# Cross-attention in raw Bass: scores moved from one head ahead to two, with a new fill schedule, K and Q of pair 1 projected a batch early, the context halves joined in place, and residual loads reordered

A Trainium2 kernel in raw Bass, reviewed for correctness before it was run.

## The reference

~~~python
import numpy as np
import jax
import jax.numpy as jnp
def _softmax(x, axis=-1):
    return jax.nn.softmax(x, axis=axis)
def _gelu(x):
    return jax.nn.gelu(x, approximate=True)
def _silu(x):
    return jax.nn.silu(x)
def _sigmoid(x):
    return jax.nn.sigmoid(x)
def _layernorm(x, axis=-1, eps=1e-05):
    m = jnp.mean(x, axis=axis, keepdims=True)
    v = jnp.var(x, axis=axis, keepdims=True)
    return (x - m) / jnp.sqrt(v + eps)
def _scatter_add(tgt, idx, src, axis=0):
    return tgt.at[idx].add(src)
def _segment_sum(src, seg, n):
    return jax.ops.segment_sum(src, seg, n)
kernel_name = 'mk_xattn_seq_d1_seqx_r2_822750'
def setup_inputs(seed: int=0):
    np.random.seed(seed)
    _w = jnp.asarray
    def _rec_inputs():
        import jax
        import jax.numpy as jnp
        _rk = jax.random.key(seed)
        x = -0.0002928 + 1 * jax.random.normal(jax.random.fold_in(_rk, 1), (16, 512, 512), jnp.float32)
        _lenS = 512 - jax.random.randint(jax.random.fold_in(_rk, 7), (16,), 0, max(1, 512 // 4) + 1, jnp.int32)
        _lenS2 = 512 - jax.random.randint(jax.random.fold_in(_rk, 8), (16,), 0, max(1, 512 // 4) + 1, jnp.int32)
        _ctx_1024P = jax.random.normal(jax.random.fold_in(_rk, 11), (16, 16, 512), jnp.float32)
        _ctx_1024c = jax.random.dirichlet(jax.random.fold_in(_rk, 511), 0.3 * jnp.ones((16,), jnp.float32), (16, 512))
        _ctx_1024t = jnp.einsum('bsk,bkd->bsd', _ctx_1024c, _ctx_1024P)
        _ctx_1024t = _ctx_1024t * jax.lax.rsqrt(jnp.mean(jnp.square(_ctx_1024t)) + 1e-12) * 0.953939
        ctx_1024 = -1.39393e-06 + 0.999914 * (_ctx_1024t + 0.3 * jax.random.normal(jax.random.fold_in(_rk, 611), (16, 512, 512), jnp.float32))
        _validS = jnp.arange(512)[None, :] < _lenS[:, None]
        _validS2 = jnp.arange(512)[None, :] < _lenS2[:, None]
        _causal = jnp.tril(jnp.ones((512, 512), dtype=bool))
        mask_Bx1xSxS2_fk1 = jnp.where(jnp.broadcast_to(_validS2[:, None, None, :], (16, 1, 512, 512)), 1.0, 0.0).astype(jnp.float32)
        return (x, ctx_1024, mask_Bx1xSxS2_fk1)
    x, ctx_1024, mask_Bx1xSxS2_fk1 = _rec_inputs()
    def _L0_xattn_setup():
        import jax, jax.numpy as jnp
        import numpy as np
        B, S, D = (2, 1024, 512)
        H, DH = (16, 64)
        LN_EPS = 1e-05
        key = jax.random.key(seed)
        ks = jax.random.split(key, 12)
        scale = 1.0 / np.sqrt(D)
        inp = {'q': jax.random.normal(ks[0], (B, S, D), jnp.float32), 'k': jax.random.normal(ks[1], (B, S, D), jnp.float32), 'v': jax.random.normal(ks[2], (B, S, D), jnp.float32), 'mask': (jax.random.uniform(ks[3], (B, 1, S, S)) < 0.9).astype(jnp.float32), 'Wq': jax.random.normal(ks[4], (D, H * DH), jnp.float32) * scale, 'bq': jnp.zeros((H * DH,), jnp.float32), 'Wk': jax.random.normal(ks[5], (D, H * DH), jnp.float32) * scale, 'bk': jnp.zeros((H * DH,), jnp.float32), 'Wv': jax.random.normal(ks[6], (D, H * DH), jnp.float32) * scale, 'bv': jnp.zeros((H * DH,), jnp.float32), 'Wo': jax.random.normal(ks[7], (H * DH, D), jnp.float32) * scale, 'bo': jnp.zeros((D,), jnp.float32), 'gamma': jnp.ones((D,), jnp.float32), 'beta': jnp.zeros((D,), jnp.float32)}
        return inp
    _L0_xattn_all = _L0_xattn_setup()
    _L0_xattn_in = {k: v for k, v in _L0_xattn_all.items() if k in ('Wq', 'bq', 'Wk', 'bk', 'Wv', 'bv', 'Wo', 'bo', 'gamma', 'beta')}
    del _L0_xattn_all
    return {'x': x, 'ctx_1024': ctx_1024, 'mask_Bx1xSxS2_fk1': mask_Bx1xSxS2_fk1, 'L0_xattn_Wq': _L0_xattn_in['Wq'], 'L0_xattn_bq': _L0_xattn_in['bq'], 'L0_xattn_Wk': _L0_xattn_in['Wk'], 'L0_xattn_bk': _L0_xattn_in['bk'], 'L0_xattn_Wv': _L0_xattn_in['Wv'], 'L0_xattn_bv': _L0_xattn_in['bv'], 'L0_xattn_Wo': _L0_xattn_in['Wo'], 'L0_xattn_bo': _L0_xattn_in['bo'], 'L0_xattn_gamma': _L0_xattn_in['gamma'], 'L0_xattn_beta': _L0_xattn_in['beta']}
def reference(x, ctx_1024, mask_Bx1xSxS2_fk1, L0_xattn_Wq, L0_xattn_bq, L0_xattn_Wk, L0_xattn_bk, L0_xattn_Wv, L0_xattn_bv, L0_xattn_Wo, L0_xattn_bo, L0_xattn_gamma, L0_xattn_beta):
    import jax
    import jax.numpy as jnp
    def _L0_xattn_ref(q, k, v, mask, Wq, bq, Wk, bk, Wv, bv, Wo, bo, gamma, beta):
        import jax, jax.numpy as jnp
        import numpy as np
        B, S, D = (2, 1024, 512)
        H, DH = (16, 64)
        LN_EPS = 1e-05
        b, s, _ = q.shape
        Q = (q @ Wq + bq).reshape(b, s, H, DH).transpose(0, 2, 1, 3)
        K = (k @ Wk + bk).reshape(b, s, H, DH).transpose(0, 2, 1, 3)
        V = (v @ Wv + bv).reshape(b, s, H, DH).transpose(0, 2, 1, 3)
        scores = jnp.einsum('bhqd,bhkd->bhqk', Q, K) / jnp.sqrt(jnp.float32(DH))
        scores = scores * mask
        attn = jax.nn.softmax(scores, axis=-1)
        ctx = jnp.einsum('bhqk,bhkd->bhqd', attn, V)
        ctx = ctx.transpose(0, 2, 1, 3).reshape(b, s, H * DH)
        out = ctx @ Wo + bo
        x = q + out
        mu = jnp.mean(x, axis=-1, keepdims=True)
        var = jnp.var(x, axis=-1, keepdims=True)
        return (x - mu) * jax.lax.rsqrt(var + LN_EPS) * gamma + beta
    x = _L0_xattn_ref(x, ctx_1024, ctx_1024, mask_Bx1xSxS2_fk1, L0_xattn_Wq, L0_xattn_bq, L0_xattn_Wk, L0_xattn_bk, L0_xattn_Wv, L0_xattn_bv, L0_xattn_Wo, L0_xattn_bo, L0_xattn_gamma, L0_xattn_beta)
    return x
_drawn_inputs = setup_inputs
def setup_inputs(seed=0):
    import zlib
    import numpy as np
    out = dict(_drawn_inputs(seed))
    spreads = {'L0_xattn_bq': (0.0, 0.35),
     'L0_xattn_bk': (0.0, 2.0),
     'L0_xattn_bv': (0.0, 0.1),
     'L0_xattn_bo': (0.0, 0.1),
     'L0_xattn_gamma': (1.0, 0.2),
     'L0_xattn_beta': (0.0, 0.1)}
    factors = {}
    for name, (base, spread) in spreads.items():
        noise = np.random.default_rng([zlib.crc32(name.encode()), seed]).standard_normal(out[name].shape)
        drawn = base * np.exp(spread * noise) if base else spread * noise
        out[name] = jnp.asarray(drawn.astype(out[name].dtype))
    for name, factor in factors.items():
        out[name] = (out[name] * factor).astype(out[name].dtype)
    return out
~~~

## The kernel before

This version passed the check below.

~~~python
from contextlib import ExitStack
import concourse.bass as bass
from concourse import mybir
F32 = mybir.dt.float32
F32R = mybir.dt.float32r
ALU = mybir.AluOpType
ACT = mybir.ActivationFunctionType
P = 128
B, S, D = 16, 512, 512
H, DH = 16, 64
GROUPS = 2
GH = H // GROUPS
GW = GH * DH
PAIRS = GH // 2
QT, KT, DT = S // P, S // P, D // P
SCORE_SCALE = 1.0 / 8.0
LN_EPS = 1e-05
RAW_SLOTS = 4
NX = QT + KT
NSTAGED = NX + KT
DMA = 16
SCORE_BANKS, PT_BANKS, FREE_STAGES = 2, 2, 2
CTX_BANKS = 1
FILL_SCHEDULE = [
    (0, 0, "K", 1), (0, 2, "Q", 1), (0, 4, "B", 0), (0, 5, "B", 1), (0, 6, "B", 2), (0, 7, "B", 3),
    (1, 2, "K", 2), (1, 5, "Q", 2),
    (2, 5, "K", 3), (3, 2, "Q", 3),
    (3, 4, "X", 0), (3, 5, "X", 1), (3, 6, "X", 2), (3, 7, "X", 3),
    (4, 0, "X", 4), (4, 1, "X", 5), (4, 2, "X", 6), (4, 3, "X", 7),
    (4, 6, "K", 0),
    (5, 0, "A", 0), (5, 2, "A", 1), (5, 4, "A", 2), (5, 5, "A", 3),
    (6, 2, "Q", 0),
    (7, 4, "V", 0), (7, 5, "V", 1), (7, 6, "V", 2), (7, 7, "V", 3),
]
FILL_BANKS = 3
FILL_BANK = {(kind, k): n % FILL_BANKS for n, (_, _, kind, k) in enumerate(FILL_SCHEDULE)}
def fills(slot, step, first, last):
    for s, t, kind, k in FILL_SCHEDULE:
        if (s, t) != (slot, step):
            continue
        ahead = kind in "XV" or (kind in "KQ" and k == 0)
        if (kind == "B" and first) or (ahead and last):
            continue
        yield kind, k
def fill_step(kind, k):
    return next((s, t) for s, t, kd, i in FILL_SCHEDULE if (kd, i) == (kind, k))
def cross_attention(nc, x, c, mask, wq, bq, wk, bk, wv, bv, wo, bo, gamma, beta, out):
    ctx = ExitStack()
    with ctx:
        def sb(name, shape, dt=F32):
            return ctx.enter_context(nc.sbuf_tensor(name, shape, dt))
        def ps(name, shape):
            return ctx.enter_context(nc.psum_tensor(name, shape, F32))
        def sem(name):
            return ctx.enter_context(nc.semaphore(name))
        partial = nc.dram_tensor("partial", (B, S, D), F32, kind="Internal").ap()
        w_hi = {w: sb(f"w{w}_hi", [P, DT, GW], F32R) for w in "qkv"}
        w_lo = {w: sb(f"w{w}_lo", [P, DT, GW], F32R) for w in "qkv"}
        w_hi["o"] = sb("wo_hi", [P, PAIRS, D], F32R)
        w_lo["o"] = sb("wo_lo", [P, PAIRS, D], F32R)
        xT = {t: (sb(f"{t}T_hi", [P, DT, S], F32R), sb(f"{t}T_lo", [P, DT, S], F32R)) for t in "cx"}
        q_stack = sb("q_stack", [P, 2, 2, S], F32R)
        k_twice = sb("k_twice", [P, 2, 2, 2, S], F32R)
        v_sb = sb("v_sb", [P, KT, 2 * GW], F32R)
        mask_sb = sb("mask_sb", [P, QT, S])
        acc = sb("acc", [P, QT, D])
        raw = sb("raw", [P, RAW_SLOTS, D])
        stage = sb("stage", [P, 2, S])
        probs = sb("probs", [P, 2, QT, S])
        pT_hi = sb("pT_hi", [P, KT, S], F32R)
        pT_lo = sb("pT_lo", [P, KT, S], F32R)
        ctxT_hi = sb("ctxT_hi", [P, 2, S], F32R)
        ctxT_lo = sb("ctxT_lo", [P, 2, S], F32R)
        crossed = sb("crossed", [P, S])
        ctxT = sb("ctxT", [P, S])
        gamma_b, beta_b, bo_b = sb("gamma_b", [P, D]), sb("beta_b", [P, D]), sb("bo_b", [P, D])
        ident = sb("ident", [P, P])
        bias_col = {n: sb(f"b{n}_col", [P, GROUPS * PAIRS]) for n in "qkv"}
        row_max, neg_max = sb("row_max", [P, 2, QT]), sb("neg_max", [P, 2, QT])
        row_sum, inv_sum = sb("row_sum", [P, 2, QT]), sb("inv_sum", [P, 2, QT])
        stats, moments = sb("stats", [P, QT, 6]), sb("moments", [P, QT, 2])
        eps4, half4 = sb("eps4", [P, QT]), sb("half4", [P, QT])
        var_eps, rstd = sb("var_eps", [P, QT]), sb("rstd", [P, QT])
        score_ps = ps("score_ps", [P, SCORE_BANKS, S])
        pT_ps = ps("pT_ps", [P, PT_BANKS, S])
        ctx_ps = ps("ctx_ps", [P, S])
        fill_ps = ps("fill_ps", [P, FILL_BANKS, S])
        consts_in = sem("consts_in")
        consts_set = sem("consts_set")
        w_in = {w: sem(f"w_in_{w}") for w in "qkvo"}
        w_hi_done = sem("w_hi_done")
        w_split = sem("w_split")
        raw_in = [sem(f"raw_in{r}") for r in range(RAW_SLOTS)]
        mask_in = [sem(f"mask_in{q}") for q in range(QT)]
        acc_in = [sem(f"acc_in{q}") for q in range(QT)]
        stored = [sem(f"stored{q}") for q in range(QT)]
        x_ready = sem("x_ready")
        v_ready = sem("v_ready")
        staged = sem("staged")
        stage_hi = sem("stage_hi")
        stage_split = sem("stage_split")
        qk_ready = sem("qk_ready")
        qk_hi = sem("qk_hi")
        qk_lo = sem("qk_lo")
        k_dup = [[sem(f"k_dup{i}{a}") for a in "ab"] for i in range(2)]
        s_ready = sem("s_ready")
        masked = sem("masked")
        max_negated = sem("max_negated")
        exp_done = sem("exp_done")
        sum_inverted = sem("sum_inverted")
        p_ready = sem("p_ready")
        t_ready = sem("t_ready")
        pT_hi_done = sem("pT_hi_done")
        pT_split = sem("pT_split")
        pv_ready = sem("pv_ready")
        ctx_crossed = sem("ctx_crossed")
        ctx_added = sem("ctx_added")
        ctx_hi_done = sem("ctx_hi_done")
        ctx_split = sem("ctx_split")
        out_ready = sem("out_ready")
        acc_added = sem("acc_added")
        bo_added = sem("bo_added")
        stats_done = sem("stats_done")
        moments_done = sem("moments_done")
        eps_added = sem("eps_added")
        rstd_done = sem("rstd_done")
        centered = sem("centered")
        normed = sem("normed")
        waits_passed = sem("waits_passed")
        def staged_no(n, kind, k):
            return n * NSTAGED + (k if kind == "X" else NX + k) + 1
        def qk_no(n, kind, p):
            return n * 2 * PAIRS + 2 * p + (kind == "Q") + 1
        def out_no(n, kind, q):
            return n * 2 * QT + (q if kind == "A" else QT + q) + 1
        def fill_read(n, kind, k):
            if kind in "XV":
                return staged, staged_no(n, kind, k)
            if kind in "KQ":
                return qk_lo, qk_no(n, kind, k)
            return acc_added, out_no(n, kind, k)
        def batch_of(it, slot, kind, k):
            if kind == "B":
                return it - 1
            return it + 1 if kind in "XV" or (kind in "KQ" and k == 0) else it
        def batches(eng, prologue, body, epilogue):
            for g in range(GROUPS):
                prologue(g)
                body(g, 0, True, False)
                with eng.Fori(1, B - 1) as b:
                    body(g, b, False, False)
                body(g, B - 1, False, True)
                epilogue(g)
        def wait_alone(eng, semaphore, value):
            eng.wait_ge(semaphore, value)
            if not isinstance(value, int):
                eng.sem_inc(waits_passed, 1)
        def head_at(it, slot, last):
            if slot + 1 < GH:
                return it, slot + 1
            return (None, None) if last else (it + 1, 0)
        def v_part(tile, lo):
            view = v_sb[:, tile, :].rearrange("p (j a e) -> p j a e", a=4, e=DH)
            return view[:, :, 1:3, :] if lo else view[:, :, 0:4:3, :]
        block = ctx.enter_context(nc.Block())
        @block.sync
        def _(sp):
            for n, vec in (("q", bq), ("k", bk), ("v", bv)):
                with nc.allow_non_contiguous_dma(reason="once, 1024 values to columns"):
                    sp.dma_start(bias_col[n][:, :], vec.rearrange("(j p) -> p j", p=P)).then_inc(consts_in, DMA)
            for dst, vec in ((gamma_b, gamma), (beta_b, beta), (bo_b, bo)):
                sp.dma_start(dst[:, :], vec.partition_broadcast(P)).then_inc(consts_in, DMA)
            def load_raw(n, b, j):
                if isinstance(n, int) and n * NX + j < RAW_SLOTS:
                    pass
                else:
                    sp.wait_ge(x_ready, n * NX + j - RAW_SLOTS + 1)
                src, t = (c, j) if j < KT else (x, j - KT)
                sp.dma_start(raw[:, j % RAW_SLOTS, :], src[b, t * P:(t + 1) * P, :]).then_inc(
                    raw_in[j % RAW_SLOTS], DMA)
            def load_mask(n, b, q):
                if not (isinstance(n, int) and n == 0):
                    sp.wait_ge(masked, (n * GH - 1) * QT + q + 1 + SCORE_BANKS)
                sp.dma_start(mask_sb[:, q, :], mask[b, 0, q * P:(q + 1) * P, :]).then_inc(mask_in[q], DMA)
            def load_acc(g, it, b, q, first):
                if not (isinstance(it, int) and it == 0):
                    sp.wait_ge(stored[q], it * DMA)
                src = (x, partial)[g]
                sp.dma_start(acc[:, q, :], src[b, q * P:(q + 1) * P, :]).then_inc(acc_in[q], DMA)
            def store(g, it, b, q):
                if g == 0:
                    sp.wait_ge(acc_added, out_no(it, "B", q))
                else:
                    sp.wait_ge(normed, (it - B) * QT + q + 1)
                dst = (partial, out)[g]
                sp.dma_start(dst[b, q * P:(q + 1) * P, :], acc[:, q, :]).then_inc(stored[q], DMA)
            def prologue(g):
                if g:
                    sp.wait_ge(out_ready, out_no(g * B - 1, "B", QT - 1))
                cols = slice(g * GW, (g + 1) * GW)
                for i, (w, mat) in enumerate((("q", wq), ("k", wk), ("v", wv), ("o", wo))):
                    if i >= 2:
                        sp.wait_ge(w_split, 4 * g + i - 1)
                    src = mat[cols, :].rearrange("(j p) n -> p j n", p=P) if w == "o" else \
                        mat[:, cols].rearrange("(j p) n -> p j n", p=P)
                    sp.dma_start(probs[:, i % 2, :, :], src).then_inc(w_in[w], DMA)
                    if i < 2:
                        for j in range(4 * i, 4 * i + 4):
                            if i == 0:
                                load_raw(g * B, 0, j)
                for j in range(RAW_SLOTS, NX):
                    load_raw(g * B, 0, j)
                for q in range(QT):
                    load_mask(g * B, 0, q)
            def body(g, b, first, last):
                it = b + g * B
                if not last:
                    for j in range(RAW_SLOTS):
                        load_raw(it + 1, b + 1, j)
                for q in range(QT):
                    if not first:
                        store(g, it - 1, b - 1, q)
                for q in range(QT):
                    load_acc(g, it, b, q, first)
                if not last:
                    for j in range(RAW_SLOTS, NX):
                        load_raw(it + 1, b + 1, j)
                    for q in range(QT):
                        load_mask(it + 1, b + 1, q)
            def epilogue(g):
                for q in range(QT):
                    store(g, g * B + B - 1, B - 1, q)
            batches(sp, prologue, body, epilogue)
            for q in range(QT):
                sp.wait_ge(stored[q], GROUPS * B * DMA)
        @block.tensor
        def _(pe):
            def three_products(bank, lhs, rhs, tiles, more=None):
                todo = [(a, r, t) for t in tiles for a, r in ((0, 0), (1, 0), (0, 1))]
                for n, (a, r, t) in enumerate(todo):
                    mm = nc.tensor.matmul(bank, lhs(a, t), rhs(r, t), start=(n == 0), stop=(n == len(todo) - 1))
                return mm
            def fill(n, kind, k, free):
                if free is not None:
                    pe.wait_ge(*free)
                bank = fill_ps[:, FILL_BANK[kind, k], :]
                if kind == "X":
                    pe.wait_ge(raw_in[k % RAW_SLOTS], (n * (NX // RAW_SLOTS) + k // RAW_SLOTS + 1) * DMA)
                    for t in range(DT):
                        mm = nc.tensor.transpose(bank[:, t * P:(t + 1) * P], raw[:, k % RAW_SLOTS, t * P:(t + 1) * P],
                                                 ident[:, :])
                    mm.then_inc(x_ready, 1)
                elif kind in "KQ":
                    if k == 0:
                        pe.wait_ge(stage_split, staged_no(n, "X", NX - 1 if kind == "Q" else KT - 1) + FREE_STAGES)
                    w = kind.lower()
                    act = xT["x" if kind == "Q" else "c"]
                    three_products(bank, lambda a, t: (w_hi, w_lo)[a][w][:, t, k * P:(k + 1) * P],
                                   lambda r, t: act[r][:, t, :], range(DT)).then_inc(qk_ready, 1)
                elif kind == "V":
                    three_products(bank, lambda a, t: xT["c"][a][:, t, k * P:(k + 1) * P],
                                   lambda r, t: (w_hi, w_lo)[r]["v"][:, t, :], range(DT)).then_inc(v_ready, 1)
                else:
                    pair0 = 0 if kind == "A" else 2
                    if k == 0:
                        pe.wait_ge(ctx_split, n * PAIRS + pair0 + 2)
                    three_products(bank, lambda a, t: (ctxT_hi, ctxT_lo)[a][:, t % 2, k * P:(k + 1) * P],
                                   lambda r, t: (w_hi, w_lo)[r]["o"][:, t, :], (pair0, pair0 + 1)).then_inc(out_ready, 1)
            def scores(n, h, q):
                par, ab = (h // 2) % 2, h % 2
                if q == 0:
                    pe.wait_ge(qk_lo, qk_no(n, "Q", h // 2))
                    pe.wait_ge(k_dup[par][ab], (n * 2 + h // 4 + 1) * DMA)
                pe.wait_ge(masked, (n * GH + h) * QT + q + 1)
                bank = score_ps[:, q % SCORE_BANKS, :]
                qs = q_stack[:, par, ab, q * P:(q + 1) * P]
                nc.tensor.matmul(bank, qs, k_twice[:, par, ab, 0, :], start=True, stop=False)
                nc.tensor.matmul(bank, qs, k_twice[:, par, ab, 1, :], start=False, stop=True).then_inc(s_ready, 1)
            def transposes(it, h, t):
                if t == 0:
                    pe.wait_ge(p_ready, (it * GH + h + 1) * QT)
                pe.wait_ge(pT_split, (it * GH + h) * KT + t + 1)
                for q in range(QT):
                    mm = nc.tensor.transpose(pT_ps[:, t % PT_BANKS, q * P:(q + 1) * P],
                                             probs[:, h % 2, q, t * P:(t + 1) * P], ident[:, :])
                mm.then_inc(t_ready, 1)
            def values(it, h, t):
                if h == 0 and t == 0:
                    pe.wait_ge(stage_split, staged_no(it, "V", KT - 1) + FREE_STAGES)
                if t == 0:
                    pe.wait_ge(ctx_added, it * GH + h + 1)
                pe.wait_ge(pT_split, (it * GH + h) * KT + t + 1 + PT_BANKS)
                v = v_sb[:, t, h * P:(h + 1) * P]
                nc.tensor.matmul(ctx_ps[:, :], v, pT_hi[:, t, :], start=(t == 0), stop=False)
                mm = nc.tensor.matmul(ctx_ps[:, :], v, pT_lo[:, t, :], start=False, stop=(t == KT - 1))
                if t == KT - 1:
                    mm.then_inc(pv_ready, 1)
            def prologue(g):
                n = g * B
                if g == 0:
                    pe.wait_ge(consts_set, 4)
                users = {}
                for kind, k in [("X", j) for j in range(NX)] + [("K", 0), ("Q", 0)] + [("V", t) for t in range(KT)]:
                    bank = FILL_BANK[kind, k]
                    free = users.get(bank)
                    if free is None and g:
                        free = (acc_added, out_no(n - 1, "B", QT - 1))
                    if kind == "K":
                        pe.wait_ge(w_split, 4 * g + 4)
                    fill(n, kind, k, free)
                    users[bank] = fill_read(n, kind, k)
                for q in range(QT):
                    if n == 0 and q < SCORE_BANKS:
                        pe.wait_ge(masked, q + 1)
                    scores(n, 0, q)
            def body(g, b, first, last):
                it = b + g * B
                users = {FILL_BANK["V", t]: fill_read(it, "V", t) for t in range(KT)}
                for slot in range(GH):
                    for step in range(8):
                        if step < 4:
                            transposes(it, slot, step)
                            n, h = head_at(it, slot, last)
                            if n is not None:
                                scores(n, h, step)
                        else:
                            values(it, slot, step - 4)
                        for kind, k in fills(slot, step, first, last):
                            n = batch_of(it, slot, kind, k)
                            bank = FILL_BANK[kind, k]
                            fill(n, kind, k, users[bank])
                            users[bank] = fill_read(n, kind, k)
            def epilogue(g):
                it = g * B + B - 1
                users = {FILL_BANK["A", q]: fill_read(it, "A", q) for q in range(QT)}
                for q in range(QT):
                    bank = FILL_BANK["B", q]
                    fill(it, "B", q, users[bank])
                    users[bank] = fill_read(it, "B", q)
            batches(pe, prologue, body, epilogue)
        @block.scalar
        def _(act):
            def evacuate(n, kind, k):
                bank = fill_ps[:, FILL_BANK[kind, k], :]
                if kind in "XV":
                    i = staged_no(n, kind, k)
                    act.wait_ge(*((x_ready, n * NX + k + 1) if kind == "X" else (v_ready, n * KT + k + 1)))
                    act.wait_ge(stage_split, i)
                    slot = (k if kind == "X" else NX + k) % 2
                    nc.scalar.activation(stage[:, slot, :], bank, ACT.Copy).then_inc(staged, 1)
                elif kind in "KQ":
                    act.wait_ge(qk_ready, qk_no(n, kind, k))
                    for ab, part in ((0, slice(0, DH)), (1, slice(DH, P))):
                        dst = k_twice[part, k % 2, ab, 0, :] if kind == "K" else q_stack[part, k % 2, ab, :]
                        last = nc.scalar.activation(dst, bank[part, :], ACT.Identity,
                                                    bias=bias_of(kind, n, k)[part, :])
                    last.then_inc(qk_hi, 1)
            group = [0]
            def bias_of(kind, n, k):
                col = group[0] * PAIRS + k
                return bias_col[kind.lower()][:, col:col + 1]
            def duplicate_keys(n, p):
                act.wait_ge(qk_lo, qk_no(n, "K", p))
                for ab, (a, z) in ((0, (slice(0, DH), slice(DH, P))), (1, (slice(DH, P), slice(0, DH)))):
                    act.dma_start(k_twice[z, p % 2, ab, :, :].bitcast(F32),
                                  k_twice[a, p % 2, ab, :, :].bitcast(F32)).then_inc(k_dup[p % 2][ab], DMA)
            def exponentials(n, h, half):
                act.wait_ge(max_negated, (n * GH + h) * 2 + half + 1)
                for q in (2 * half, 2 * half + 1):
                    nc.scalar.activation(probs[:, h % 2, q, :], probs[:, h % 2, q, :], ACT.Exp,
                                         bias=neg_max[:, h % 2, q:q + 1],
                                         accum_out=row_sum[:, h % 2, q:q + 1]).then_inc(exp_done, 1)
            def transposed_hi(it, h, t):
                act.wait_ge(t_ready, (it * GH + h) * KT + t + 1)
                nc.scalar.activation(pT_hi[:, t, :], pT_ps[:, t % PT_BANKS, :], ACT.Copy).then_inc(pT_hi_done, 1)
            def cross(it, h):
                act.wait_ge(pv_ready, it * GH + h + 1)
                dst, src = (slice(0, DH), slice(DH, P)) if h % 2 == 0 else (slice(DH, P), slice(0, DH))
                nc.scalar.activation(crossed[dst, :], ctx_ps[src, :], ACT.Copy).then_inc(ctx_crossed, 1)
            def prologue(g):
                group[0] = g
                if g == 0:
                    act.wait_ge(consts_in, 6 * DMA)
                n = g * B
                for i, w in enumerate("qkvo"):
                    act.wait_ge(w_in[w], (g + 1) * DMA)
                    nc.scalar.activation(w_hi[w][:, :, :], probs[:, i % 2, :, :], ACT.Copy).then_inc(w_hi_done, 1)
                for j in range(NX):
                    evacuate(n, "X", j)
                evacuate(n, "K", 0)
                duplicate_keys(n, 0)
                evacuate(n, "Q", 0)
                for t in range(KT):
                    evacuate(n, "V", t)
                exponentials(n, 0, 0)
                exponentials(n, 0, 1)
            def body(g, b, first, last):
                it = b + g * B
                for slot in range(GH):
                    n, h = head_at(it, slot, last)
                    for step in range(8):
                        if step < 4:
                            transposed_hi(it, slot, step)
                        if step == 0 and slot > 0:
                            cross(it, slot - 1)
                        if n is not None and step in (3, 5):
                            exponentials(n, h, (step - 3) // 2)
                        for kind, k in fills(slot, step, first, last):
                            evacuate(batch_of(it, slot, kind, k), kind, k)
                            if kind == "K":
                                duplicate_keys(batch_of(it, slot, kind, k), k)
                cross(it, GH - 1)
            batches(act, prologue, body, lambda g: None)
        @block.vector
        def _(dve):
            nc.vector.sem_inc(masked, SCORE_BANKS)
            nc.vector.sem_inc(pT_split, PT_BANKS)
            nc.vector.sem_inc(ctx_added, CTX_BANKS)
            group = [0]
            def mask_and_max(n, h, q):
                if h == 0:
                    dve.wait_ge(mask_in[q], (n + 1) * DMA)
                wait_alone(dve, s_ready, (n * GH + h) * QT + q + 1)
                nc.vector.tensor_tensor_reduce(
                    out=probs[:, h % 2, q, :], in0=score_ps[:, q % SCORE_BANKS, :], in1=mask_sb[:, q, :],
                    scale=SCORE_SCALE, scalar=-3.0e38, op0=ALU.mult, op1=ALU.max,
                    accum_out=row_max[:, h % 2, q:q + 1]).then_inc(masked, 1)
            def invert_sums(n, h, half):
                dve.wait_ge(exp_done, (n * GH + h) * QT + 2 * half + 2)
                cols = slice(2 * half, 2 * half + 2)
                nc.vector.reciprocal(inv_sum[:, h % 2, cols], row_sum[:, h % 2, cols]).then_inc(sum_inverted, 1)
            def transposed_lo(it, h, t):
                dve.wait_ge(pT_hi_done, (it * GH + h) * KT + t + 1)
                nc.vector.tensor_tensor(pT_lo[:, t, :], pT_ps[:, t % PT_BANKS, :], pT_hi[:, t, :],
                                        ALU.subtract).then_inc(pT_split, 1)
            def add_context(it, h):
                dve.wait_ge(ctx_crossed, it * GH + h + 1)
                if h % 2 == 0 and not (isinstance(it, int) and it == 0 and h == 0):
                    dve.wait_ge(ctx_split, it * PAIRS + h // 2)
                part = slice(0, DH) if h % 2 == 0 else slice(DH, P)
                col = group[0] * PAIRS + h // 2
                nc.vector.scalar_tensor_tensor(
                    out=ctxT[part, :], in0=ctx_ps[part, :], scalar=bias_col["v"][part, col:col + 1],
                    in1=crossed[part, :], op0=ALU.add, op1=ALU.add).then_inc(ctx_added, 1)
            def evacuate(n, kind, k):
                bank = fill_ps[:, FILL_BANK[kind, k], :]
                if kind in "KQ":
                    dve.wait_ge(qk_hi, qk_no(n, kind, k))
                    col = group[0] * PAIRS + k
                    for ab, part, other in ((0, slice(0, DH), slice(DH, P)), (1, slice(DH, P), slice(0, DH))):
                        hi = k_twice[part, k % 2, ab, 0, :] if kind == "K" else q_stack[part, k % 2, ab, :]
                        lo = k_twice[part, k % 2, ab, 1, :] if kind == "K" else q_stack[other, k % 2, ab, :]
                        last = nc.vector.scalar_tensor_tensor(
                            out=lo, in0=bank[part, :], scalar=bias_col[kind.lower()][part, col:col + 1], in1=hi,
                            op0=ALU.add, op1=ALU.subtract)
                    last.then_inc(qk_lo, 1)
                elif kind in "AB":
                    dve.wait_ge(out_ready, out_no(n, kind, k))
                    if kind == "A":
                        dve.wait_ge(acc_in[k], (n + 1) * DMA)
                        if group[0] == 0:
                            dve.wait_ge(bo_added, n * QT + k + 1)
                    else:
                        dve.wait_ge(acc_added, out_no(n, "A", k))
                    nc.vector.tensor_tensor(acc[:, k, :], bank, acc[:, k, :], ALU.add).then_inc(acc_added, 1)
            def layer_norm(it, slot, step):
                n = it - B
                if slot == 1 and step < 4:
                    dve.wait_ge(acc_added, out_no(it, "B", step))
                    nc.vector.bn_stats(stats[:, step, :], acc[:, step, :]).then_inc(stats_done, 1)
                elif slot == 1:
                    q = step - 4
                    wait_alone(dve, stats_done, n * QT + q + 1)
                    nc.vector.bn_aggr(moments[:, q, :], stats[:, q, :]).then_inc(moments_done, 1)
                elif slot == 2 and step < 4:
                    dve.wait_ge(moments_done, (n + 1) * QT)
                    nc.vector.scalar_tensor_tensor(
                        out=acc[:, step, :], in0=acc[:, step, :], scalar=moments[:, step, 0:1], in1=gamma_b[:, :],
                        op0=ALU.subtract, op1=ALU.mult).then_inc(centered, 1)
                elif slot == 2:
                    q = step - 4
                    dve.wait_ge(rstd_done, n + 1)
                    dve.wait_ge(centered, n * QT + q + 1)
                    nc.vector.scalar_tensor_tensor(
                        out=acc[:, q, :], in0=acc[:, q, :], scalar=rstd[:, q:q + 1], in1=beta_b[:, :],
                        op0=ALU.mult, op1=ALU.add).then_inc(normed, 1)
            def prologue(g):
                group[0] = g
                if g == 0:
                    dve.wait_ge(consts_in, 6 * DMA)
                n = g * B
                for i, w in enumerate("qkvo"):
                    dve.wait_ge(w_hi_done, 4 * g + i + 1)
                    nc.vector.tensor_tensor(w_lo[w][:, :, :], probs[:, i % 2, :, :], w_hi[w][:, :, :],
                                            ALU.subtract).then_inc(w_split, 1)
                evacuate(n, "K", 0)
                evacuate(n, "Q", 0)
                for q in range(QT):
                    mask_and_max(n, 0, q)
                invert_sums(n, 0, 0)
                invert_sums(n, 0, 1)
            def body(g, b, first, last):
                it = b + g * B
                for slot in range(GH):
                    n, h = head_at(it, slot, last)
                    for step in range(8):
                        if step < 4:
                            transposed_lo(it, slot, step)
                            if n is not None:
                                mask_and_max(n, h, step)
                        if step == 1 and slot > 0:
                            add_context(it, slot - 1)
                        if n is not None and step in (4, 6):
                            invert_sums(n, h, (step - 4) // 2)
                        for kind, k in fills(slot, step, first, last):
                            evacuate(batch_of(it, slot, kind, k), kind, k)
                        if g == 1 and not first and slot in (1, 2):
                            layer_norm(it - 1, slot, step)
                add_context(it, GH - 1)
            def epilogue(g):
                it = g * B + B - 1
                for q in range(QT):
                    evacuate(it, "B", q)
                if g == 1:
                    for slot in (1, 2):
                        for step in range(8):
                            layer_norm(it, slot, step)
            batches(dve, prologue, body, epilogue)
        @block.gpsimd
        def _(pool):
            nc.gpsimd.sem_inc(stage_split, FREE_STAGES)
            nc.gpsimd.memset(ident[:, :], 0.0).then_inc(consts_set, 1)
            nc.gpsimd.memset(eps4[:, :], LN_EPS).then_inc(consts_set, 1)
            nc.gpsimd.memset(half4[:, :], -0.5).then_inc(consts_set, 1)
            pool.wait_ge(consts_set, 3)
            nc.gpsimd.affine_select(out=ident[:, :], in_=ident[:, :], compare_op=ALU.not_equal, fill=1.0, base=0,
                                    pattern=[[-1, P]], channel_multiplier=1).then_inc(consts_set, 1)
            def split_staged(n, kind, k):
                i = staged_no(n, kind, k)
                wait_alone(pool, staged, i)
                if kind == "X":
                    hi, lo = (z[:, :, (k % KT) * P:(k % KT + 1) * P] for z in xT["c" if k < KT else "x"])
                    src = stage[:, k % 2, :].rearrange("p (t s) -> p t s", t=DT)
                else:
                    hi, lo = v_part(k, False), v_part(k, True)
                    src = stage[:, (NX + k) % 2, :].rearrange("p (j a e) -> p j a e", a=2, e=DH)
                nc.gpsimd.tensor_scalar(hi, src, 1.0, 1.0, ALU.mult, ALU.mult).then_inc(stage_hi, 1)
                pool.wait_ge(stage_hi, i)
                nc.gpsimd.tensor_tensor(lo, src, hi, ALU.subtract).then_inc(stage_split, 1)
            def negate_max(n, h, half):
                wait_alone(pool, masked, (n * GH + h) * QT + 2 * half + 2 + SCORE_BANKS)
                cols = slice(2 * half, 2 * half + 2)
                nc.gpsimd.tensor_scalar(neg_max[:, h % 2, cols], row_max[:, h % 2, cols], -1.0, 1.0, ALU.mult,
                                        ALU.mult).then_inc(max_negated, 1)
            def normalize(n, h, half):
                wait_alone(pool, sum_inverted, (n * GH + h) * 2 + half + 1)
                for q in (2 * half, 2 * half + 1):
                    nc.gpsimd.tensor_scalar(probs[:, h % 2, q, :], probs[:, h % 2, q, :], inv_sum[:, h % 2, q:q + 1],
                                            1.0, ALU.mult, ALU.mult).then_inc(p_ready, 1)
            def split_context(it, p):
                i = it * PAIRS + p + 1
                wait_alone(pool, ctx_added, it * GH + 2 * p + 2 + CTX_BANKS)
                nc.gpsimd.tensor_scalar(ctxT_hi[:, p % 2, :], ctxT[:, :], 1.0, 1.0, ALU.mult,
                                        ALU.mult).then_inc(ctx_hi_done, 1)
                pool.wait_ge(ctx_hi_done, i)
                nc.gpsimd.tensor_tensor(ctxT_lo[:, p % 2, :], ctxT[:, :], ctxT_hi[:, p % 2, :],
                                        ALU.subtract).then_inc(ctx_split, 1)
            def add_bo(it, q):
                pool.wait_ge(acc_in[q], (it + 1) * DMA)
                nc.gpsimd.tensor_tensor(acc[:, q, :], acc[:, q, :], bo_b[:, :], ALU.add).then_inc(bo_added, 1)
            def inverse_deviation(it):
                n = it - B
                pool.wait_ge(moments_done, (n + 1) * QT)
                nc.gpsimd.tensor_tensor(var_eps[:, :], moments[:, :, 1], eps4[:, :], ALU.add).then_inc(eps_added, 1)
                pool.wait_ge(eps_added, n + 1)
                nc.gpsimd.tensor_tensor(rstd[:, :], var_eps[:, :], half4[:, :], ALU.pow).then_inc(rstd_done, 1)
            def prologue(g):
                if g == 0:
                    pool.wait_ge(consts_in, 6 * DMA)
                n = g * B
                for j in range(NX):
                    split_staged(n, "X", j)
                for t in range(KT):
                    split_staged(n, "V", t)
                for half in range(2):
                    negate_max(n, 0, half)
                for half in range(2):
                    normalize(n, 0, half)
            def body(g, b, first, last):
                it = b + g * B
                for slot in range(GH):
                    n, h = head_at(it, slot, last)
                    for step in range(8):
                        if n is not None and step in (2, 4):
                            negate_max(n, h, (step - 2) // 2)
                        if n is not None and step in (5, 7):
                            normalize(n, h, (step - 5) // 2)
                        if step == 2 and slot in (2, 4, 6):
                            split_context(it, slot // 2 - 1)
                        if g == 0 and slot == 3 and step < 4:
                            add_bo(it, step)
                        if g == 1 and not first and slot == 2 and step == 0:
                            inverse_deviation(it - 1)
                        for kind, k in fills(slot, step, first, last):
                            if kind in "XV":
                                split_staged(batch_of(it, slot, kind, k), kind, k)
                split_context(it, PAIRS - 1)
            def epilogue(g):
                if g == 1:
                    inverse_deviation(g * B + B - 1)
            batches(pool, prologue, body, epilogue)
_INS = ['x', 'ctx_1024', 'mask_Bx1xSxS2_fk1', 'L0_xattn_Wq', 'L0_xattn_bq', 'L0_xattn_Wk', 'L0_xattn_bk',
        'L0_xattn_Wv', 'L0_xattn_bv', 'L0_xattn_Wo', 'L0_xattn_bo', 'L0_xattn_gamma', 'L0_xattn_beta']
def kernel(**inputs):
    import numpy as _np
    import concourse.bacc as _bacc
    from concourse import mybir as _mybir
    from concourse.bass_utils import run_bass_kernel_spmd as _run
    nc = _bacc.Bacc("TRN2", target_bir_lowering=False, num_devices=1, dynamic_dma_scratch_size=1024)
    arrays, args = {}, []
    for name in _INS:
        a = _np.ascontiguousarray(inputs[name])
        arrays[f"in_{name}"] = a
        args.append(nc.dram_tensor(f"in_{name}", a.shape, _mybir.dt.from_np(a.dtype), kind="ExternalInput").ap())
    args.append(nc.dram_tensor("out_0", (B, S, D), F32, kind="ExternalOutput").ap())
    cross_attention(nc, *args)
    r = _run(nc, [arrays], core_ids=[0])
    return r.results[0]["out_0"]
~~~

## The change

The softmax chain gets a longer lead. Scores for head `slot + 2` are issued among the value products, and exponentials, sums and normalization spread over the following slot. To feed this, K and Q of pairs 0 and 1 are projected one batch early and the fill schedule is repacked over the three fill banks. The `crossed` buffer goes away because ScalarE writes the swapped half directly into `ctxT` and VectorE adds onto it. In the second group, the `acc` loads follow the second half of the raw loads, so their waits for `stored` do not hold back those raw loads.

~~~diff
--- before.py
+++ after.py
@@ -21,30 +21,29 @@
 DMA = 16
 SCORE_BANKS, PT_BANKS, FREE_STAGES = 2, 2, 2
 CTX_BANKS = 1
 FILL_SCHEDULE = [
-    (0, 0, "K", 1), (0, 2, "Q", 1), (0, 4, "B", 0), (0, 5, "B", 1), (0, 6, "B", 2), (0, 7, "B", 3),
-    (1, 2, "K", 2), (1, 5, "Q", 2),
-    (2, 5, "K", 3), (3, 2, "Q", 3),
-    (3, 4, "X", 0), (3, 5, "X", 1), (3, 6, "X", 2), (3, 7, "X", 3),
-    (4, 0, "X", 4), (4, 1, "X", 5), (4, 2, "X", 6), (4, 3, "X", 7),
-    (4, 6, "K", 0),
-    (5, 0, "A", 0), (5, 2, "A", 1), (5, 4, "A", 2), (5, 5, "A", 3),
-    (6, 2, "Q", 0),
+    (0, 1, "K", 2), (0, 3, "B", 0), (0, 4, "B", 1), (0, 5, "B", 2), (0, 6, "B", 3),
+    (1, 1, "Q", 2),
+    (2, 0, "K", 3), (2, 2, "Q", 3),
+    (3, 0, "X", 0), (3, 1, "X", 1), (3, 2, "X", 2), (3, 3, "X", 3),
+    (3, 4, "X", 4), (3, 5, "X", 5), (3, 6, "X", 6), (3, 7, "X", 7),
+    (4, 1, "K", 0), (4, 4, "A", 0), (4, 6, "A", 1),
+    (5, 0, "Q", 0), (5, 2, "A", 2), (5, 4, "A", 3),
+    (6, 0, "K", 1), (6, 2, "Q", 1),
     (7, 4, "V", 0), (7, 5, "V", 1), (7, 6, "V", 2), (7, 7, "V", 3),
 ]
 FILL_BANKS = 3
 FILL_BANK = {(kind, k): n % FILL_BANKS for n, (_, _, kind, k) in enumerate(FILL_SCHEDULE)}
+def is_ahead(kind, k):
+    return kind in "XV" or (kind in "KQ" and k < 2)
 def fills(slot, step, first, last):
     for s, t, kind, k in FILL_SCHEDULE:
         if (s, t) != (slot, step):
             continue
-        ahead = kind in "XV" or (kind in "KQ" and k == 0)
-        if (kind == "B" and first) or (ahead and last):
+        if (kind == "B" and first) or (is_ahead(kind, k) and last):
             continue
         yield kind, k
-def fill_step(kind, k):
-    return next((s, t) for s, t, kd, i in FILL_SCHEDULE if (kd, i) == (kind, k))
 def cross_attention(nc, x, c, mask, wq, bq, wk, bk, wv, bv, wo, bo, gamma, beta, out):
     ctx = ExitStack()
     with ctx:
         def sb(name, shape, dt=F32):
@@ -70,9 +69,8 @@
         pT_hi = sb("pT_hi", [P, KT, S], F32R)
         pT_lo = sb("pT_lo", [P, KT, S], F32R)
         ctxT_hi = sb("ctxT_hi", [P, 2, S], F32R)
         ctxT_lo = sb("ctxT_lo", [P, 2, S], F32R)
-        crossed = sb("crossed", [P, S])
         ctxT = sb("ctxT", [P, S])
         gamma_b, beta_b, bo_b = sb("gamma_b", [P, D]), sb("beta_b", [P, D]), sb("bo_b", [P, D])
         ident = sb("ident", [P, P])
         bias_col = {n: sb(f"b{n}_col", [P, GROUPS * PAIRS]) for n in "qkv"}
@@ -138,12 +136,12 @@
                 return staged, staged_no(n, kind, k)
             if kind in "KQ":
                 return qk_lo, qk_no(n, kind, k)
             return acc_added, out_no(n, kind, k)
-        def batch_of(it, slot, kind, k):
+        def batch_of(it, kind, k):
             if kind == "B":
                 return it - 1
-            return it + 1 if kind in "XV" or (kind in "KQ" and k == 0) else it
+            return it + 1 if is_ahead(kind, k) else it
         def batches(eng, prologue, body, epilogue):
             for g in range(GROUPS):
                 prologue(g)
                 body(g, 0, True, False)
@@ -154,12 +152,12 @@
         def wait_alone(eng, semaphore, value):
             eng.wait_ge(semaphore, value)
             if not isinstance(value, int):
                 eng.sem_inc(waits_passed, 1)
-        def head_at(it, slot, last):
-            if slot + 1 < GH:
-                return it, slot + 1
-            return (None, None) if last else (it + 1, 0)
+        def head_at(it, h, last):
+            if h < GH:
+                return it, h
+            return (None, None) if last else (it + 1, h - GH)
         def v_part(tile, lo):
             view = v_sb[:, tile, :].rearrange("p (j a e) -> p j a e", a=4, e=DH)
             return view[:, :, 1:3, :] if lo else view[:, :, 0:4:3, :]
         block = ctx.enter_context(nc.Block())
@@ -181,9 +179,9 @@
             def load_mask(n, b, q):
                 if not (isinstance(n, int) and n == 0):
                     sp.wait_ge(masked, (n * GH - 1) * QT + q + 1 + SCORE_BANKS)
                 sp.dma_start(mask_sb[:, q, :], mask[b, 0, q * P:(q + 1) * P, :]).then_inc(mask_in[q], DMA)
-            def load_acc(g, it, b, q, first):
+            def load_acc(g, it, b, q):
                 if not (isinstance(it, int) and it == 0):
                     sp.wait_ge(stored[q], it * DMA)
                 src = (x, partial)[g]
                 sp.dma_start(acc[:, q, :], src[b, q * P:(q + 1) * P, :]).then_inc(acc_in[q], DMA)
@@ -219,13 +217,18 @@
                         load_raw(it + 1, b + 1, j)
                 for q in range(QT):
                     if not first:
                         store(g, it - 1, b - 1, q)
-                for q in range(QT):
-                    load_acc(g, it, b, q, first)
+                if g == 0:
+                    for q in range(QT):
+                        load_acc(g, it, b, q)
                 if not last:
                     for j in range(RAW_SLOTS, NX):
                         load_raw(it + 1, b + 1, j)
+                if g == 1:
+                    for q in range(QT):
+                        load_acc(g, it, b, q)
+                if not last:
                     for q in range(QT):
                         load_mask(it + 1, b + 1, q)
             def epilogue(g):
                 for q in range(QT):
@@ -294,46 +297,47 @@
                 nc.tensor.matmul(ctx_ps[:, :], v, pT_hi[:, t, :], start=(t == 0), stop=False)
                 mm = nc.tensor.matmul(ctx_ps[:, :], v, pT_lo[:, t, :], start=False, stop=(t == KT - 1))
                 if t == KT - 1:
                     mm.then_inc(pv_ready, 1)
+            users = {}
             def prologue(g):
                 n = g * B
                 if g == 0:
                     pe.wait_ge(consts_set, 4)
-                users = {}
-                for kind, k in [("X", j) for j in range(NX)] + [("K", 0), ("Q", 0)] + [("V", t) for t in range(KT)]:
+                users.clear()
+                for kind, k in [("X", j) for j in range(NX)] + [("K", 0), ("Q", 0), ("K", 1), ("Q", 1)] + \
+                        [("V", t) for t in range(KT)]:
                     bank = FILL_BANK[kind, k]
                     free = users.get(bank)
                     if free is None and g:
                         free = (acc_added, out_no(n - 1, "B", QT - 1))
-                    if kind == "K":
+                    if (kind, k) == ("K", 0):
                         pe.wait_ge(w_split, 4 * g + 4)
                     fill(n, kind, k, free)
                     users[bank] = fill_read(n, kind, k)
-                for q in range(QT):
-                    if n == 0 and q < SCORE_BANKS:
-                        pe.wait_ge(masked, q + 1)
-                    scores(n, 0, q)
+                for h in range(2):
+                    for q in range(QT):
+                        scores(n, h, q)
             def body(g, b, first, last):
                 it = b + g * B
-                users = {FILL_BANK["V", t]: fill_read(it, "V", t) for t in range(KT)}
+                users.clear()
+                users.update((FILL_BANK["V", t], fill_read(it, "V", t)) for t in range(KT))
                 for slot in range(GH):
                     for step in range(8):
                         if step < 4:
                             transposes(it, slot, step)
-                            n, h = head_at(it, slot, last)
-                            if n is not None:
-                                scores(n, h, step)
                         else:
                             values(it, slot, step - 4)
+                            n, h = head_at(it, slot + 2, last)
+                            if n is not None:
+                                scores(n, h, step - 4)
                         for kind, k in fills(slot, step, first, last):
-                            n = batch_of(it, slot, kind, k)
+                            n = batch_of(it, kind, k)
                             bank = FILL_BANK[kind, k]
                             fill(n, kind, k, users[bank])
                             users[bank] = fill_read(n, kind, k)
             def epilogue(g):
                 it = g * B + B - 1
-                users = {FILL_BANK["A", q]: fill_read(it, "A", q) for q in range(QT)}
                 for q in range(QT):
                     bank = FILL_BANK["B", q]
                     fill(it, "B", q, users[bank])
                     users[bank] = fill_read(it, "B", q)
@@ -374,10 +378,12 @@
                 act.wait_ge(t_ready, (it * GH + h) * KT + t + 1)
                 nc.scalar.activation(pT_hi[:, t, :], pT_ps[:, t % PT_BANKS, :], ACT.Copy).then_inc(pT_hi_done, 1)
             def cross(it, h):
                 act.wait_ge(pv_ready, it * GH + h + 1)
+                if h % 2 == 0 and not (isinstance(it, int) and it == 0 and h == 0):
+                    act.wait_ge(ctx_split, it * PAIRS + h // 2)
                 dst, src = (slice(0, DH), slice(DH, P)) if h % 2 == 0 else (slice(DH, P), slice(0, DH))
-                nc.scalar.activation(crossed[dst, :], ctx_ps[src, :], ACT.Copy).then_inc(ctx_crossed, 1)
+                nc.scalar.activation(ctxT[dst, :], ctx_ps[src, :], ACT.Copy).then_inc(ctx_crossed, 1)
             def prologue(g):
                 group[0] = g
                 if g == 0:
                     act.wait_ge(consts_in, 6 * DMA)
@@ -386,30 +392,33 @@
                     act.wait_ge(w_in[w], (g + 1) * DMA)
                     nc.scalar.activation(w_hi[w][:, :, :], probs[:, i % 2, :, :], ACT.Copy).then_inc(w_hi_done, 1)
                 for j in range(NX):
                     evacuate(n, "X", j)
-                evacuate(n, "K", 0)
-                duplicate_keys(n, 0)
-                evacuate(n, "Q", 0)
+                for p in range(2):
+                    evacuate(n, "K", p)
+                    duplicate_keys(n, p)
+                    evacuate(n, "Q", p)
                 for t in range(KT):
                     evacuate(n, "V", t)
                 exponentials(n, 0, 0)
                 exponentials(n, 0, 1)
+                exponentials(n, 1, 0)
             def body(g, b, first, last):
                 it = b + g * B
                 for slot in range(GH):
-                    n, h = head_at(it, slot, last)
                     for step in range(8):
                         if step < 4:
                             transposed_hi(it, slot, step)
                         if step == 0 and slot > 0:
                             cross(it, slot - 1)
-                        if n is not None and step in (3, 5):
-                            exponentials(n, h, (step - 3) // 2)
+                        for at, ahead, half in ((1, 1, 1), (7, 2, 0)):
+                            n, h = head_at(it, slot + ahead, last)
+                            if step == at and n is not None:
+                                exponentials(n, h, half)
                         for kind, k in fills(slot, step, first, last):
-                            evacuate(batch_of(it, slot, kind, k), kind, k)
+                            evacuate(batch_of(it, kind, k), kind, k)
                             if kind == "K":
-                                duplicate_keys(batch_of(it, slot, kind, k), k)
+                                duplicate_keys(batch_of(it, kind, k), k)
                 cross(it, GH - 1)
             batches(act, prologue, body, lambda g: None)
         @block.vector
         def _(dve):
@@ -434,15 +443,13 @@
                 nc.vector.tensor_tensor(pT_lo[:, t, :], pT_ps[:, t % PT_BANKS, :], pT_hi[:, t, :],
                                         ALU.subtract).then_inc(pT_split, 1)
             def add_context(it, h):
                 dve.wait_ge(ctx_crossed, it * GH + h + 1)
-                if h % 2 == 0 and not (isinstance(it, int) and it == 0 and h == 0):
-                    dve.wait_ge(ctx_split, it * PAIRS + h // 2)
                 part = slice(0, DH) if h % 2 == 0 else slice(DH, P)
                 col = group[0] * PAIRS + h // 2
                 nc.vector.scalar_tensor_tensor(
                     out=ctxT[part, :], in0=ctx_ps[part, :], scalar=bias_col["v"][part, col:col + 1],
-                    in1=crossed[part, :], op0=ALU.add, op1=ALU.add).then_inc(ctx_added, 1)
+                    in1=ctxT[part, :], op0=ALU.add, op1=ALU.add).then_inc(ctx_added, 1)
             def evacuate(n, kind, k):
                 bank = fill_ps[:, FILL_BANK[kind, k], :]
                 if kind in "KQ":
                     dve.wait_ge(qk_hi, qk_no(n, kind, k))
@@ -492,29 +499,32 @@
                 for i, w in enumerate("qkvo"):
                     dve.wait_ge(w_hi_done, 4 * g + i + 1)
                     nc.vector.tensor_tensor(w_lo[w][:, :, :], probs[:, i % 2, :, :], w_hi[w][:, :, :],
                                             ALU.subtract).then_inc(w_split, 1)
-                evacuate(n, "K", 0)
-                evacuate(n, "Q", 0)
-                for q in range(QT):
-                    mask_and_max(n, 0, q)
-                invert_sums(n, 0, 0)
-                invert_sums(n, 0, 1)
+                for p in range(2):
+                    evacuate(n, "K", p)
+                    evacuate(n, "Q", p)
+                for h in range(2):
+                    for q in range(QT):
+                        mask_and_max(n, h, q)
+                    if h == 0:
+                        invert_sums(n, 0, 0)
+                        invert_sums(n, 0, 1)
             def body(g, b, first, last):
                 it = b + g * B
                 for slot in range(GH):
-                    n, h = head_at(it, slot, last)
                     for step in range(8):
                         if step < 4:
                             transposed_lo(it, slot, step)
-                            if n is not None:
-                                mask_and_max(n, h, step)
+                        elif head_at(it, slot + 2, last)[0] is not None:
+                            mask_and_max(*head_at(it, slot + 2, last), step - 4)
                         if step == 1 and slot > 0:
                             add_context(it, slot - 1)
-                        if n is not None and step in (4, 6):
-                            invert_sums(n, h, (step - 4) // 2)
+                        n, h = head_at(it, slot + 1, last)
+                        if n is not None and step in (1, 3):
+                            invert_sums(n, h, (step - 1) // 2)
                         for kind, k in fills(slot, step, first, last):
-                            evacuate(batch_of(it, slot, kind, k), kind, k)
+                            evacuate(batch_of(it, kind, k), kind, k)
                         if g == 1 and not first and slot in (1, 2):
                             layer_norm(it - 1, slot, step)
                 add_context(it, GH - 1)
             def epilogue(g):
@@ -585,26 +595,27 @@
                 for half in range(2):
                     negate_max(n, 0, half)
                 for half in range(2):
                     normalize(n, 0, half)
+                negate_max(n, 1, 0)
             def body(g, b, first, last):
                 it = b + g * B
                 for slot in range(GH):
-                    n, h = head_at(it, slot, last)
                     for step in range(8):
-                        if n is not None and step in (2, 4):
-                            negate_max(n, h, (step - 2) // 2)
-                        if n is not None and step in (5, 7):
-                            normalize(n, h, (step - 5) // 2)
+                        for at, ahead, work, half in ((0, 1, negate_max, 1), (2, 1, normalize, 0),
+                                                      (4, 1, normalize, 1), (6, 2, negate_max, 0)):
+                            n, h = head_at(it, slot + ahead, last)
+                            if step == at and n is not None:
+                                work(n, h, half)
                         if step == 2 and slot in (2, 4, 6):
                             split_context(it, slot // 2 - 1)
                         if g == 0 and slot == 3 and step < 4:
                             add_bo(it, step)
                         if g == 1 and not first and slot == 2 and step == 0:
                             inverse_deviation(it - 1)
                         for kind, k in fills(slot, step, first, last):
                             if kind in "XV":
-                                split_staged(batch_of(it, slot, kind, k), kind, k)
+                                split_staged(batch_of(it, kind, k), kind, k)
                 split_context(it, PAIRS - 1)
             def epilogue(g):
                 if g == 1:
                     inverse_deviation(g * B + B - 1)
~~~

## The check

The check is the build for the chip, then a run in the instruction-level simulator with its race detector on. The run must end, and the outputs must be finite and agree with the reference within bounds. The ways it can end:

A. it passes
B. a data race: two accesses to the same memory (SBUF, PSUM or DRAM) that nothing orders, a PSUM bank conflict among them
C. a semaphore race: a wait that different increments can meet, or an increment or clear that is not ordered with a wait and can change what the wait sees
D. deadlock or hang: instructions wait on each other for ever, whether the build finds the cycle, the simulator stops, or the run times out
E. NaN or inf turns up in an output or on the way
F. wrong values: finite, but they differ from the reference by more than the check allows
G. a read of memory that was never written or still holds another tile's data, or an access out of bounds
H. the build refuses the kernel: no space, an operand or instruction that the hardware rules do not allow, or a check of the builder such as low-precision accumulation
I. the chip stops the program with an error

## The review, before the run

**`probs`, two slots, now refilled two heads ahead.** This place deserves the least trust. `mask_and_max` for head s+2 writes `probs[:, s % 2]` at steps 4–7 of slot s, and PE transposes head s from the same slot at steps 0–3. VectorE runs `transposed_lo(it, slot, 3)` first. That waits on `pT_hi_done`, which follows `t_ready` of the last transpose, so every read is over. Exponentials wait on `max_negated`, which follows `masked` for the right two rows. PE waits for `p_ready` of all four rows.

**Statistics by `h % 2`.**
- `row_max` of h-2 is read by `negate_max`. VectorE sees that finished through `exp_done` in `invert_sums(h-2)`, one slot before it rewrites.
- `neg_max` and `row_sum` are covered by `sum_inverted`, which GpSimd waited on before `negate_max(h, 0)`.
- `inv_sum` is covered by the transposes of h-2.

**Prologue against steady state.** A body leaves heads 0 and 1 masked, head 0 normalized, and head 1 half 0 negated and exponentiated. The prologues leave the same state. In the last body `head_at` returns None for slots 6 and 7 at lead 2, and for slot 7 at lead 1. Counts on `s_ready`, `masked`, `max_negated`, `exp_done` and `sum_inverted` therefore stay in order.

**`k_twice` and `q_stack`, two parities.** Scores use pair 1 in slots 0–1, pair 2 in 2–3, pair 3 in 4–5, and the next pair 0 in 6–7. Refills are K2 (0,1), Q2 (1,1), K3 (2,0), Q3 (2,2), K0 (4,1), Q0 (5,0), K1 (6,0), Q1 (6,2). Each comes after the last scores of its parity and before its first use at step 4. The order agrees with `qk_no`. PE has waited on both `k_dup` semaphores of a parity before its next duplicate can be issued, so no two increments mix. The value `n * 2 + h // 4 + 1` still counts correctly.

**Fill banks.** In schedule order the banks run 0, 1, 2 with V3 on 0, and the next K2 also on 0. `users` starts with V3, V1, V2 on banks 0, 1, 2, so K2 waits for V3. Prologue K0, Q0 and K1 all fall on bank 1 and wait on one another through `qk_lo`. In the epilogue, `users` holds A3, Q3 and A2 with plain integers.

**`xT` and `v_sb`.** X0 at (3,0) follows K3 and Q3 in PE order. Each V tile follows the value product that reads it.

**`ctxT` in place.** `cross` for an even head waits `ctx_split >= it * PAIRS + h // 2`, so the previous pair is split before either half is overwritten. The odd head follows on the same engine. VectorE inherits the order through `ctx_crossed`. The split for `cross` in slots 3, 5 and 7 happens at step 2 of the slot before. For slot 1 it is at the end of the previous GpSimd body. No cycle forms.

**`ctxT_hi`/`ctxT_lo`.** A3 at (5,4) precedes the last value product of head 5, on which pair 2's split depends. B3 at (0,6) precedes head 1's, on which the next pair 0's split depends.

**Hangs.** A0 at (4,4) needs pair 1's split at GpSimd (4,2), which needs VectorE (4,1); neither needs later PE work. ScalarE's `duplicate_keys` waits for VectorE at the same step, whose earlier waits ScalarE has already met. In group 1, SP waits for `normed` (slot 2), then `x_ready` (slot 3), then loads `acc` before A0. In group 0, `load_acc` stays ahead of the slot-3 `add_bo`. `load_mask` waits for head 7's masks in slot 5; head 0 needs them in slot 6.

**Build, memory and numerics.** SBUF use shrinks, and the eight PSUM banks are unchanged. All callers of `batch_of`, `head_at` and `load_acc` are updated, and `fill_step` had no users. A Copy with two register waits already existed in `evacuate`. Each VectorE add has one PSUM tensor input, and the arithmetic is the same.

Chances: A 90%, B 4%, C 1%, D 2%, E 0.5%, F 1%, G 0.5%, H 1%, I 0%.

Forecast: A

## The result

The version passed the check.

## Why

No run with a part left out is shown. What follows is read from the code, and each slip named is not run.

**`probs` under a lead of two heads.** Heads s and s+2 share `probs[:, h % 2]`. In slot s the transposes run at steps 0–3, and each reads all four query rows. `mask_and_max(*head_at(it, slot + 2, last), step - 4)` runs at steps 4–7. VectorE has by then passed `dve.wait_ge(pT_hi_done, (it * GH + h) * KT + t + 1)` for t = 3, and that count follows `t_ready` of the last transposes. Had the scores and this call both stayed at steps 0–3, row 0 could be rewritten before transposes 1–3 had read it.

**`score_ps`.** The prologue lost its extra wait under `if n == 0 and q < SCORE_BANKS`. The wait in `scores`, `(n * GH + h) * QT + q + 1`, already asks for the same value, and with the seed of 2 it means that the bank's previous user has been masked.

**K and Q numbering.** `is_ahead` now serves both `fills` and `batch_of`. Pairs 0 and 1 of the next batch are skipped in the last body and numbered `it + 1` elsewhere, so the sequence K0, Q0, … K3, Q3 matches `qk_no`. With `k == 0` kept in `batch_of`, K1 at (6, 0) would wait for counts of the current batch that were long since met.

**Fill banks.** Twenty-eight entries over three banks put V3 and the next K2 on bank 0, and `users` makes K2 wait for V3. The A fills now lie on banks 2, 0, 2, 0. An epilogue that still built `users` from A alone would have no entry for bank 1, which B0 needs, and the Python would stop with a missing key. Sharing `users` leaves Q3's entry there. `users.clear()` in each body drops entries that hold an earlier loop register.

**`ctxT` in place.** ScalarE is now the first writer, so the wait for `ctx_split` moved to `cross`. The value products wait for `ctx_added` and not for `ctx_split`. With the wait left in `add_context`, no wait in `cross` would name GpSimd's split of pair 0 before ScalarE overwrites the lower half for head 2. The order would rest on an indirect chain: GpSimd splits pair 0 at (2, 2) before it normalizes head 3's second half at (2, 4), and the transposes that ScalarE awaits just before `cross` wait for that `p_ready`. VectorE gets its order from `ctx_crossed`.

**Residual loads in group 1.** In VectorE's code, A0's add at (4, 4) comes before the mask of head 7 at slot 5, steps 4–7. The add waits for `acc_in[0]`. On SP, `load_acc` comes before `load_mask`, which waits for head 7's `masked` count. Had `load_acc` stood after `load_mask`, SP would wait for the slot-5 mask while VectorE waited at (4, 4) for the load, a deadlock. As written, `load_acc` needs only the earlier stores and the raw loads before it, whose last wait is for X3 at (3, 3).

**Projected operands.** Scores use pair 1 in slots 0–1, pair 2 in 2–3, pair 3 in 4–5 and the next pair 0 in 6–7. Each refill of a parity lies after that parity's last use in PE order: K2 at (0, 1), K3 at (2, 0), K0 at (4, 1), K1 at (6, 0). X0 at (3, 0) follows Q3 at (2, 2), the last reader of the old `xT`.

The evidence does not settle how much margin the numbers have, or whether the longer lead saves any time.

## On a chip

The printed result shows neither time on the chip nor numerical margin there. The ScalarE page of the Trainium skill gives measured `exp` errors of up to 165 ULP, and nothing shown says how closely the simulator follows that table.

## The review in hindsight

The forecast was right. The deciding step was the one on `probs`: it named the sharing of a slot by heads s and s+2, then closed it with `pT_hi_done` after the last `t_ready`. The bank count was also done with real positions, including Q3's entry in `users` at the epilogue.

Three things were thin. The review did not mention the removed prologue wait on `masked`; it is harmless because `scores` holds the same wait, but a deleted wait should be closed by name. For the new place of `load_acc` it gave the working order but not the constraint that matters most: `load_acc` must stay ahead of `load_mask`, since VectorE reaches A0's add before head 7's masks. The sentence on `duplicate_keys` was also asserted and not traced, though it holds: at K2's step, for example, ScalarE issues `transposed_hi` and the exponentials before the duplicate.

## What to carry to other kernels

When a pipeline is given one more stage of lead without more buffers, find the step at which the last reader of the shared slot finishes, and check that the new writer's engine has already waited for it. When a staging buffer is merged into its destination, find which engine now writes first and check what holds it until the last reader of the old contents is done. Recount every modulo bank assignment and every "which batch" rule from the new schedule, prologue and epilogue included, and close each deleted wait with the line that still covers it. For an in-order DMA issuer, compare its wait order with the order in which the engines reach the matching work.
